# A change to a kernel

A Trainium2 kernel in raw Bass for eight cores. Each change is traced through the code before it is run; then its result is given, and at the end why.

## The inputs

From the reference program:

~~~python
kernel_name = 'mk_prb_d1_jaxref_2048_5848e3'
def setup_inputs(seed: int = 0):
    np.random.seed(seed)
    _w = jnp.asarray
    def _L0_attn_setup():
        import jax, jax.numpy as jnp
        import numpy as np
        HIDDEN = 2048
        NUM_HEADS = 16
        HEAD_DIM = HIDDEN // NUM_HEADS
        SCALE = HEAD_DIM ** (-0.5)
        key = jax.random.key(seed)
        ks = jax.random.split(key, 5)
        B, S = (2, 2048)
        init = HIDDEN ** (-0.5)
        return {'hidden_states': jax.random.normal(ks[0], (B, S, HIDDEN), dtype=jnp.float32), 'Wq': jax.random.normal(ks[1], (HIDDEN, HIDDEN), dtype=jnp.float32) * init, 'Wk': jax.random.normal(ks[2], (HIDDEN, HIDDEN), dtype=jnp.float32) * init, 'Wv': jax.random.normal(ks[3], (HIDDEN, HIDDEN), dtype=jnp.float32) * init, 'Wo': jax.random.normal(ks[4], (HIDDEN, HIDDEN), dtype=jnp.float32) * init}
    _L0_attn_in = _L0_attn_setup()
    def _L0_ffn_setup():
        import jax, jax.numpy as jnp
        import numpy as np
        B_, S, D = (4, 4096, 2048)
        OUT = 2048
        E, R = (8, 16)
        ALPHA = 32.0
        SCALING = ALPHA / R
        key = jax.random.key(seed)
        ks = jax.random.split(key, 6)
        x = jax.random.normal(ks[0], (B_, S, D), dtype=jnp.float32)
        W_base = jax.random.normal(ks[1], (OUT, D), dtype=jnp.float32) * D ** (-0.5)
        b_base = jax.random.normal(ks[2], (OUT,), dtype=jnp.float32) * 0.01
        router_W = jax.random.normal(ks[3], (E, D), dtype=jnp.float32) * D ** (-0.5)
        A = jax.random.normal(ks[4], (E, R, D), dtype=jnp.float32) * D ** (-0.5)
        Bw = jax.random.normal(ks[5], (E, OUT, R), dtype=jnp.float32) * 0.02
        return {'x': x, 'W_base': W_base, 'b_base': b_base, 'router_W': router_W, 'A': A, 'Bw': Bw}
    _L0_ffn_in = _L0_ffn_setup()
    _d = {
        "L0_attn_hidden_states": _L0_attn_in["hidden_states"],
        "L0_attn_Wq": _L0_attn_in["Wq"],
        "L0_attn_Wk": _L0_attn_in["Wk"],
        "L0_attn_Wv": _L0_attn_in["Wv"],
        "L0_attn_Wo": _L0_attn_in["Wo"],
        "L0_ffn_W_base": _L0_ffn_in["W_base"],
        "L0_ffn_b_base": _L0_ffn_in["b_base"],
        "L0_ffn_router_W": _L0_ffn_in["router_W"],
        "L0_ffn_A": _L0_ffn_in["A"],
        "L0_ffn_Bw": _L0_ffn_in["Bw"],
    }
    _x0 = _d["L0_attn_hidden_states"]
    _d["L0_attn_hidden_states"] = jax.random.normal(jax.random.fold_in(jax.random.key(seed), 1), (4, 2048, 2048), dtype=_x0.dtype)
    del _x0
    return _d
~~~

## The kernel

This version passes the check below. Parts that the changes do not touch are left out, as marked.

~~~python
import numpy as np
import ml_dtypes
import concourse.bass as bass
import concourse.mybir as mybir
from contextlib import ExitStack
from concourse.bass_utils import run_bass_kernel_spmd
F32 = mybir.dt.float32
BF16 = mybir.dt.bfloat16
AF = mybir.ActivationFunctionType
ALU = mybir.AluOpType
AX = mybir.AxisListType
D = 2048
S = 2048
SO = 1024
H = 16
E = 8
R = 16
NC_ = 16
TW = 256
NX = S // TW
XT = NC_ * TW
NT = S // 128
ER = E * R
AW = ER + E
WC = NC_ * 128
SCALE = 128.0 ** -0.5
SHIFT = -24.0
EPS = 1e-5
LAG = 3
NP = 5
SPLIT = (0, 1, 2, 3)
BY_ROW = (5, 6, 7)
PRO = (("V", 0), ("V", 1), ("V", 2), ("V", 3), ("K", 0), ("Q", 0), ("V", 4), ("V", 5), ("V", 6), ("V", 7), ("K", 1),
       ("Q", 1), ("V", 8), ("V", 9), ("V", 10), ("V", 11), ("K", 2), ("V", 12), ("V", 13))
def pro_evicted(m):
    n = sum(kind == "V" for kind, _ in PRO[:m + 1])
    return n, m + 1 - n
def slot_units(h):
    if h == 0:
        return [("K", 0, 16), ("K", 1, 16), ("S", 7, 1), ("K", 2, 16), ("V0", 14, 16), ("V0", 15, 16), ("K0", 3, 16),
                ("Q", 0, 16), ("Q", 1, 16), ("K", 3, 16)] + [("V", i, 16) for i in range(4)]
    if h < 15:
        units = [("K", s, 16) for s in range(4)] + [("Q", s, 16) for s in range(2)]
        if h < 12:
            units += [("V", 4 * (h % 4) + i, 16) for i in range(4)]
        return units
    return [("A", t, 4) for t in range(8)] + [("B", 0, 16), ("T", 0, 2), ("B", 1, 16)]
def ticks_after(h, t):
    total = sum(u[2] for u in slot_units(h))
    steps = 15 if 12 <= h < 15 else 16
    return min(total, -(-total * (t + 1) // steps))
def units_ending(h, t):
    out, at = [], 0
    before = ticks_after(h, t - 1) if t > 0 else 0
    for i, u in enumerate(slot_units(h)):
        at += u[2]
        if before < at <= ticks_after(h, t):
            out.append(i)
    return out
UNITS_BEFORE = [sum(len([u for u in slot_units(k) if u[0] != "B"]) for k in range(h)) for h in range(16)]
def unit_done(h, kind, idx):
    return UNITS_BEFORE[h] + [u[:2] for u in slot_units(h)].index((kind, idx)) + 1
def kq_done(h):
    return unit_done(h, "K", 3) if h == 0 else unit_done(h, "Q", 1)
def means_before(i):
    return i + sum(k < i for k in SPLIT)
def turn(h, t):
    return 16 * h + t + max(h - 1, 0) + (1 if h >= 1 and t >= 2 else 0)
def sum_turn(h):
    return 16 * (h + 1) + 2 + h if h < 15 else turn(15, 15) + 1
def build():
    nc = bass.Bass("TRN2", target_bir_lowering=False)
    x_d = nc.dram_tensor("x", [NX, 128, XT], F32, kind="ExternalInput").ap()
    wq_d = nc.dram_tensor("wq", [H, 128, WC], F32, kind="ExternalInput").ap()
    wk_d = nc.dram_tensor("wk", [H, 128, WC], F32, kind="ExternalInput").ap()
    wv_d = nc.dram_tensor("wv", [4, 4, 128, WC], F32, kind="ExternalInput").ap()
    wo_d = nc.dram_tensor("wo", [NC_, 128, WC], F32, kind="ExternalInput").ap()
    wb_d = nc.dram_tensor("wb", [NC_, 128, WC], F32, kind="ExternalInput").ap()
    aw_d = nc.dram_tensor("aw", [128, NC_ * AW], F32, kind="ExternalInput").ap()
    bw_d = nc.dram_tensor("bw", [ER, D], F32, kind="ExternalInput").ap()
    bb_d = nc.dram_tensor("bb", [128, NC_], F32, kind="ExternalInput").ap()
    eye_d = nc.dram_tensor("eye", [128, 128], BF16, kind="ExternalInput").ap()
    xt_d = nc.dram_tensor("xt", [len(BY_ROW), 128, 2, D], F32, kind="ExternalInput").ap()
    y_d = nc.dram_tensor("y", [D, SO], F32, kind="ExternalOutput").ap()
    with ExitStack() as top:
        EC = top.enter_context
        def sb(name, shape, dt):
            return EC(nc.sbuf_tensor(name, shape, dt))
# ... lines 89 to 103 left out
        ones_s = sb("ones_s", [128, 128], BF16)
# ... lines 105 to 111 left out
        dm_s = sb("dm_s", [128, TW], BF16)
        dr_s = sb("dr_s", [128, TW], BF16)
# ... lines 114 to 122 left out
        mb_s = scr[:, 6 * TW:8 * TW]
        rb_s = scr[:, 8 * TW:16 * TW]
        xt_s = (attn_s[:, 12 * 1024:16 * 1024], attn_s[:, XT:2 * XT])
        stg_s = v_s[:, 0:NT * 512].bitcast(F32)
        P0 = EC(nc.psum_tensor("P0", [128, 1024], F32))
        P1 = EC(nc.psum_tensor("P1", [128, 1024], F32))
        PAV = EC(nc.psum_tensor("PAV", [128, 1024], F32))
        PPJ = EC(nc.psum_tensor("PPJ", [128, 1024], F32))
        PS = (P0, P1)
        def bank(b):
            return (P0, P1, PAV, PPJ)[b // 2][:, (b % 2) * 512:(b % 2 + 1) * 512]
        def pro_psum(m):
            return bank(4 + (m + 1) % 4)
        def sem(name):
            return EC(nc.semaphore(name))
        d_x = [sem(f"d_x{i}") for i in range(2 * NX)]
        d_xt = [sem(f"d_xt{i}") for i in range(len(BY_ROW))]
        d_wv = [sem(f"d_wv{i}") for i in range(4)]
        d_wk = [sem(f"d_wk{i}") for i in range(2)]
        d_wq = [sem(f"d_wq{i}") for i in range(2)]
        d_wo = [sem(f"d_wo{i}") for i in range(8)]
        d_xr = [sem(f"d_xr{i}") for i in range(4)]
        d_y = [sem(f"d_y{i}") for i in range(4)]
        d_aw, d_bw, d_bb, d_eye = (sem(n) for n in ("d_aw", "d_bw", "d_bb", "d_eye"))
        s_bn, s_mv, s_dm, s_dr, s_c2, a_lt, a_rt, a_ac, a_mv = (
            sem(n) for n in ("s_bn", "s_mv", "s_dm", "s_dr", "s_c2", "a_lt", "a_rt", "a_ac", "a_mv"))
        s_const, s_mp, s_mean, s_cen, s_sp, s_r, s_kq, s_xn, s_ev, s_rt, s_coll, s_norm, s_y = (
            sem(n) for n in ("s_const", "s_mp", "s_mean", "s_cen", "s_sp", "s_r", "s_kq", "s_xn", "s_ev", "s_rt",
                             "s_coll", "s_norm", "s_y"))
        a_warm, a_sq, a_ln, a_rstd, a_ev, a_turn, a_rec = (
            sem(n) for n in ("a_warm", "a_sq", "a_ln", "a_rstd", "a_ev", "a_turn", "a_rec"))
        t_m1, t_m2, t_s1, t_s2, t_r, t_pro, t_unit, t_sc, t_av, t_sum, t_base, t_y = (
            sem(n) for n in ("t_m1", "t_m2", "t_s1", "t_s2", "t_r", "t_pro", "t_unit", "t_sc", "t_av", "t_sum",
                             "t_base", "t_y"))
        xn4 = xn_s[:].rearrange("p (t c k) -> p t c k", c=NC_, k=TW)
        def xslice(c, s):
            if s < 2:
                return xn_s[:, 2 * s * XT:(2 * s + 2) * XT].rearrange("p (t c k) -> p t c k", c=NC_, k=128)[:, :, c, :]
            return xn4[:, 2 * s:2 * s + 2, c, :]
        def pair(buf, o, c):
            return buf[:, o:o + XT].rearrange("p (t c k) -> p t c k", c=NC_, k=128)[:, :, c, :]
        def xtok(c, t):
            if t // 2 in SPLIT:
                o = t * (XT // 2) + c * 128
                return xn_s[:, o:o + 128]
            o = (t // 2) * XT + c * TW + (t % 2) * 128
            return xn_s[:, o:o + 128]
        def two(ap, s=0):
            return ap.rearrange("p (a b) -> p a b", b=128 if s < 2 else TW)
        def wslot(i):
            return w_s[:, i * WC:(i + 1) * WC]
        def wk(h, c):
            return wslot(4 + 2 * (h % 2))[:, c * 128:(c + 1) * 128]
        def wq(h, c):
            return wslot(5 + 2 * (h % 2))[:, c * 128:(c + 1) * 128]
        def wv(c):
            return w_s[:, c * 512:(c + 1) * 512]
        def kbuf(h):
            return k_s[:, (h % 2) * S:(h % 2 + 1) * S]
        def qbuf(h):
            return q_s[:, (h % 2) * SO:(h % 2 + 1) * SO]
        def vbuf(g, t):
            o = ((g % 2) * NT + t) * 512
            return v_s[:, o:o + 512]
        def pbuf(i):
            return p_s[:, (i % NP) * SO:(i % NP + 1) * SO]
        def sumbuf(h):
            return sum_s[:, (h % 2) * SO:(h % 2 + 1) * SO]
        def ybank(u):
            return bank(((6, 7), (0, 1), (2, 3), (4, 5))[u // 2 % 4][u % 2])
        def xres(u):
            return stg_s[:, (u % 4) * 512:(u % 4 + 1) * 512]
        def yout(u):
            return stg_s[:, (4 + u % 4) * 512:(5 + u % 4) * 512]
        block = EC(nc.Block())
        @block.sync
        def _(e):
            e.dma_start(out=eye_s[:], in_=eye_d).then_inc(d_eye, 16)
            e.dma_start(out=bb_s[:], in_=bb_d).then_inc(d_bb, 16)
            for u in range(32):
# ... lines 203 to 207 left out
                for i in range(2):
                    src = x_d[2 * s + i].rearrange("p (h w) -> p h w", h=2)[:, :, j * 128:(j + 1) * 128]
                    dst = xres(u)[:, i * TW:(i + 1) * TW].rearrange("p (h k) -> p h k", h=2)
                    e.dma_start(out=dst, in_=src).then_inc(d_xr[u % 4], 16)
        @block.gpsimd
        def _(e):
            def load_x(i):
                for half in range(2):
                    o = i * XT + half * (XT // 2)
                    e.dma_start(out=xn_s[:, o:o + XT // 2], in_=x_d[i, :, half * (XT // 2):(half + 1) * (XT // 2)]
                                ).then_inc(d_x[2 * i + half], 16)
            def load_wv(g):
                for part in range(4):
                    e.dma_start(out=wslot(part), in_=wv_d[g, part]).then_inc(d_wv[part], 16)
            def load_wkq(h):
                e.dma_start(out=wslot(4 + 2 * (h % 2)), in_=wk_d[h]).then_inc(d_wk[h % 2], 16)
                e.dma_start(out=wslot(5 + 2 * (h % 2)), in_=wq_d[h]).then_inc(d_wq[h % 2], 16)
            def load_wo(n):
                src = (wb_d, wo_d)[n % 2][n // 2]
                e.dma_start(out=wslot(n % 8), in_=src).then_inc(d_wo[n % 8], 16)
# ... lines 228 to 270 left out
        def _(e):
# ... lines 272 to 277 left out
            def xchunks(i, half):
                o = i * XT + half * (XT // 2)
                if i in SPLIT:
                    return xn_s[:, o:o + XT // 2].rearrange("p (c k) -> p c k", k=128)
                return xn_s[:, o:o + XT // 2].rearrange("p (c k) -> p c k", k=TW)
            def rows(buf, i):
                return buf[:, i * TW:(i + 1) * TW].unsqueeze(1).to_broadcast([128, NC_ // 2, TW])
            def token_rows(buf, t, n):
                return buf[:, t * 128:(t + 1) * 128].unsqueeze(1).to_broadcast([128, n, 128])
            def token_parts(t):
                e.wait_ge(t_m1, t - 3)
                if t >= 5:
                    e.wait_ge(t_m2, t)
                e.tensor_copy(mp_s[:, 0:128], bank(0)[:, 0:128]).then_inc(s_mp, 1)
                e.wait_ge(s_mp, 2 * (t - 4) + 1)
                e.tensor_sub(mp_s[:, TW:TW + 128], bank(0)[:, 0:128], mp_s[:, 0:128]).then_inc(s_mp, 1)
            def mean_parts(i):
                e.wait_ge(t_m1, 5)
                e.wait_ge(t_m2, means_before(i))
                e.tensor_copy(mp_s[:, 0:TW], bank(0)[:, 0:TW]).then_inc(s_mp, 1)
                e.wait_ge(s_mp, 9)
                e.tensor_sub(mp_s[:, TW:2 * TW], bank(0)[:, 0:TW], mp_s[:, 0:TW]).then_inc(s_mp, 1)
            def centre(i):
                e.wait_ge(t_m2, means_before(i) + 1)
                e.wait_ge(s_cen, 2 * i)
                e.tensor_copy(mb_s[:, (i % 2) * TW:(i % 2 + 1) * TW], bank(1)[:, 0:TW]).then_inc(s_mean, 1)
                e.wait_ge(s_mean, means_before(i) + 1)
                for half in range(2):
                    if i in BY_ROW:
                        e.wait_ge(d_x[2 * i + half], 16)
                    e.tensor_sub(xchunks(i, half), xchunks(i, half), rows(mb_s, i % 2)).then_inc(s_cen, 1)
            def centre_tokens(t):
                e.wait_ge(t_m2, t + 1)
                if t >= 4:
                    e.wait_ge(s_cen, t - 3)
                e.tensor_copy(mb_s[:, (t % 4) * 128:(t % 4 + 1) * 128], bank(1)[:, 0:128]).then_inc(s_mean, 1)
                e.wait_ge(s_mean, t + 1)
                for k in range(2):
                    o = t * (XT // 2) + k * (XT // 4)
                    part = xn_s[:, o:o + XT // 4].rearrange("p (c k) -> p c k", k=128)
                    e.tensor_sub(part, part, token_rows(mb_s, t % 4, 8)).then_inc(s_cen if k else s_c2, 1)
            def square_parts(i):
                e.wait_ge(t_s1, i + 1)
                if i >= 1:
                    e.wait_ge(t_s2, i)
                e.tensor_copy(sp_s[:, 0:TW], bank(2)[:, 0:TW]).then_inc(s_sp, 1)
                e.wait_ge(s_sp, 2 * i + 1)
                e.tensor_sub(sp_s[:, TW:2 * TW], bank(2)[:, 0:TW], sp_s[:, 0:TW]).then_inc(s_sp, 1)
            def by_token(i):
                e.wait_ge(t_r, i + 1)
                e.tensor_copy(r_s[:, 2 * i:2 * i + 2], bank(3)[:, TW:TW + 2]).then_inc(s_r, 1)
            def row_moments(i, k):
                n = BY_ROW.index(i)
                if k == 0:
                    e.wait_ge(d_xt[n], 16)
                if n >= 1:
                    e.wait_ge(s_mv, 2 * n)
                for j in range(4):
                    e.bn_stats(out=bn_s[:, (4 * k + j) * 6:(4 * k + j + 1) * 6],
                               in_=xt_s[n % 2][:, k * D + j * 512:k * D + (j + 1) * 512]).then_inc(s_bn, 1)
                e.wait_ge(s_bn, 8 * n + 4 * k + 4)
                o = 2 * (2 * n + k)
                e.bn_aggr(out=mv_s[:, o:o + 2], in_=bn_s[:, 24 * k:24 * k + 24]).then_inc(s_mv, 1)
            def diagonals(i):
                n = BY_ROW.index(i)
                e.wait_ge(d_eye, 16)
                e.wait_ge(s_mv, 2 * n + 1 if i == 7 else 2 * n + 2)
                if i == 7:
                    e.wait_ge(a_mv, 1)
                if n >= 1:
                    e.wait_ge(t_s2, i)
                for k in range(2):
                    o = 2 * (2 * n + k)
                    e.tensor_scalar(dm_s[:, k * 128:(k + 1) * 128], eye_s[:], mv_s[:, o:o + 1], 1.0,
                                    ALU.mult, ALU.mult).then_inc(s_dm, 1)
                e.wait_ge(a_rt, n + 1)
                for k in range(2):
                    e.tensor_scalar(dr_s[:, k * 128:(k + 1) * 128], eye_s[:], r_s[:, 2 * i + k:2 * i + k + 1], 1.0,
                                    ALU.mult, ALU.mult).then_inc(s_dr, 1)
            def evict_kq(kind, s):
                m = PRO.index((kind, s))
                e.wait_ge(t_pro, m + 1)
                e.wait_ge(a_rstd, 2 * s + 2)
                dst = kbuf(0) if kind == "K" else qbuf(0)
                e.tensor_mul(dst[:, s * 512:(s + 1) * 512], pro_psum(m), rb_s[:, s * 512:(s + 1) * 512]
                             ).then_inc(s_kq, 1)
            def scale(i, halves=(0, 1)):
                if i < 6:
                    e.wait_ge(t_pro, (6, 6, 12, 12, 17, 17)[i])
                else:
                    e.wait_ge(t_unit, unit_done(0, "K0", 3))
                if i < 7:
                    e.wait_ge(a_rstd, i + 1)
                else:
                    e.wait_ge(s_ev, unit_done(0, "S", 7))
                if i not in BY_ROW:
                    e.wait_ge(a_sq, 2 * i + 2)
                e.wait_ge(s_cen, 2 * i + 2)
                for half in halves:
                    by = token_rows(rb_s, 2 * i + half, NC_) if i in SPLIT else rows(rb_s, i)
                    e.tensor_mul(xchunks(i, half), xchunks(i, half), by).then_inc(s_xn, 1)
            centre_tokens(0)
            centre_tokens(1)
            centre_tokens(2)
            square_parts(0)
            centre_tokens(3)
            by_token(0)
# ... lines 385 to 406 left out
            evict_kq("K", 1)
            by_token(3)
            square_parts(4)
            row_moments(5, 1)
            evict_kq("Q", 1)
            diagonals(5)
            centre(5)
            by_token(4)
            row_moments(6, 0)
            row_moments(6, 1)
            diagonals(6)
            centre(6)
            row_moments(7, 0)
            evict_kq("K", 2)
            scale(2)
            scale(3)
            diagonals(7)
            scale(4)
            scale(5)
            def collapse(g):
                h, t = g // 16, g % 16
                e.wait_ge(a_turn, turn(h, t) + 1)
                if t == 0:
                    if h >= 2:
                        e.wait_ge(t_sum, h - 1)
                    e.tensor_copy(sumbuf(h), pbuf(g)).then_inc(s_coll, 1)
                else:
                    e.wait_ge(s_coll, g)
                    e.tensor_add(sumbuf(h), sumbuf(h), pbuf(g)).then_inc(s_coll, 1)
            def normalise(h):
                e.wait_ge(a_rec, h + 1)
                e.wait_ge(t_av, 16 * (h + 1))
                e.tensor_mul(attn_s[:, h * SO:(h + 1) * SO], PAV[:], rec_s[:]).then_inc(s_norm, 1)
            def evict(h, i):
                kind, idx, _ = slot_units(h)[i]
                n = UNITS_BEFORE[h] + (8 if kind == "T" else i)
                src = bank(7 if kind == "T" else 6 + n % 2)
                e.wait_ge(t_unit, n + 1)
                if kind == "K":
                    e.wait_ge(t_sc, 16 * h)
                    e.tensor_copy(kbuf(h + 1)[:, idx * 512:(idx + 1) * 512], src).then_inc(s_ev, 1)
                if kind == "Q":
                    e.wait_ge(t_sc, 16 * h)
                    e.tensor_copy(qbuf(h + 1)[:, idx * 512:(idx + 1) * 512], src).then_inc(s_ev, 1)
                if kind == "V":
                    g = h // 4 + 1
                    if g >= 2:
                        e.wait_ge(t_av, 64 * (g - 1))
                    e.tensor_copy(vbuf(g, idx), src).then_inc(s_ev, 1)
                if kind == "A":
                    mk = mk_s[:, idx * E:(idx + 1) * E]
                    e.reduce_max(mx_s[:, idx:idx + 1], src[:, ER:AW], axis=AX.X).then_inc(s_rt, 1)
                    e.wait_ge(s_rt, 2 * idx + 1)
                    e.tensor_scalar(mk, src[:, ER:AW], mx_s[:, idx:idx + 1], 2.0,
                                    ALU.is_equal, ALU.mult).then_inc(s_rt, 1)
                    e.wait_ge(s_rt, 2 * idx + 2)
                    e.tensor_mul(hm_s[:, idx * 128:(idx + 1) * 128].rearrange("p (a b) -> p a b", b=R),
                                 src[:, 0:ER].rearrange("p (a b) -> p a b", b=R),
                                 mk.unsqueeze(2).to_broadcast([128, E, R])).then_inc(s_ev, 1)
                if kind == "T":
                    e.tensor_copy(ht_s[:], src.bitcast(BF16)).then_inc(s_ev, 1)
                if kind == "S":
                    e.wait_ge(s_cen, 14)
                    e.tensor_copy(mb_s[:, TW:2 * TW], src[:, 0:TW]).then_inc(s_mean, 1)
                    e.tensor_copy(rb_s[:, 7 * TW:8 * TW], src[:, TW:2 * TW]).then_inc(s_ev, 1)
                    e.wait_ge(s_mean, means_before(NX))
                    for half in range(2):
                        e.wait_ge(d_x[14 + half], 16)
                        e.tensor_sub(xchunks(7, half), xchunks(7, half), rows(mb_s, 1)).then_inc(s_cen, 1)
                if kind == "V0":
                    e.wait_ge(a_rt, 3)
                    e.tensor_scalar(vbuf(0, idx), src, r_s[:, idx:idx + 1], 1.0, ALU.mult, ALU.mult).then_inc(s_ev, 1)
                if kind == "K0":
                    e.wait_ge(a_rstd, 7)
                    e.wait_ge(s_ev, unit_done(0, "S", 7))
                    e.tensor_mul(kbuf(0)[:, 3 * 512:4 * 512], src, rb_s[:, 3 * 512:4 * 512]).then_inc(s_ev, 1)
            for h in range(H):
                for t in range(16):
                    if h + t > 0:
                        collapse(16 * h + t - 1)
                    if h == 0 and t in (7, 8):
                        scale(t - 1)
                    for i in units_ending(h, t):
                        if slot_units(h)[i][0] != "B":
                            evict(h, i)
                    if h >= 1 and t == 2:
                        normalise(h - 1)
            collapse(255)
            normalise(15)
            e.wait_ge(d_bb, 16)
            for u in range(31):
                j = u // 2
                e.wait_ge(t_y, u + 1)
                e.wait_ge(d_xr[u % 4], 32 * (u // 4 + 1))
                if u >= 4:
                    e.wait_ge(d_y[u % 4], 16 * (u // 4))
                e.scalar_tensor_tensor(yout(u), ybank(u), bb_s[:, j:j + 1], xres(u),
                                       ALU.add, ALU.add).then_inc(s_y, 1)
# ... lines 505 to 513 left out
        def _(e):
            e.wait_ge(s_const, 1)
            e.activation(warm_s[:], c_s[:, 2:3], AF.Exp, bias=c_s[:, 2:3]).then_inc(a_warm, 1)
            def square(i, half):
                e.wait_ge(s_cen, 2 * i + half + 1)
                if i >= 2:
                    e.wait_ge(t_s1, i - 1)
                o, q = i * XT + half * (XT // 2), (i % 2) * XT + half * (XT // 2)
                e.activation(sq_s[:, q:q + XT // 2], xn_s[:, o:o + XT // 2], AF.Square,
                             bias=c_s[:, 2:3]).then_inc(a_sq, 1)
            def rstd(i):
                e.wait_ge(t_s2, i + 1)
                if i >= 1:
                    e.wait_ge(a_rstd, i)
                e.activation(ln_s, bank(3)[:, 0:TW], AF.Ln, bias=c_s[:, 1:2]).then_inc(a_ln, 1)
                e.wait_ge(a_ln, i + 1)
                e.activation(rb_s[:, i * TW:(i + 1) * TW], ln_s, AF.Exp, bias=c_s[:, 2:3],
                             scale=-0.5).then_inc(a_rstd, 1)
            def last_row_moments():
                rows, o = xt_s[0][:, D:2 * D], 2 * (2 * 2 + 1)
                e.wait_ge(d_xt[2], 16)
                e.activation(rows, rows, AF.Copy, accum_out=ac_s[:, 0:1]).then_inc(a_ac, 1)
                e.wait_ge(a_ac, 1)
                e.activation(mv_s[:, o:o + 1], ac_s[:, 0:1], AF.Copy, scale=1.0 / D).then_inc(a_ac, 1)
                e.activation(ac_s[:, 1:2], ac_s[:, 0:1], AF.Copy, scale=-1.0 / D).then_inc(a_ac, 1)
                e.wait_ge(a_ac, 3)
                e.activation(rows, rows, AF.Square, bias=ac_s[:, 1:2], accum_out=ac_s[:, 2:3]).then_inc(a_ac, 1)
                e.wait_ge(a_ac, 4)
                e.activation(mv_s[:, o + 1:o + 2], ac_s[:, 2:3], AF.Copy, scale=1.0 / D).then_inc(a_mv, 1)
            def row_rstd(i):
                n = BY_ROW.index(i)
                e.wait_ge(s_mv, 2 * n + 1 if i == 7 else 2 * n + 2)
                if i == 7:
                    e.wait_ge(a_mv, 1)
                if n >= 1:
                    e.wait_ge(a_rt, n)
                e.activation(lt_s[:], mv_s[:, 4 * n:4 * n + 4].rearrange("p (k v) -> p k v", v=2)[:, :, 1], AF.Ln,
                             bias=c_s[:, 1:2]).then_inc(a_lt, 1)
                e.wait_ge(a_lt, n + 1)
                e.activation(r_s[:, 2 * i:2 * i + 2], lt_s[:], AF.Exp, bias=c_s[:, 2:3], scale=-0.5).then_inc(a_rt, 1)
            def spread_rstd(i):
                e.wait_ge(t_s2, i + 1)
                e.activation(rb_s[:, i * TW:(i + 1) * TW], bank(2)[:, 0:TW], AF.Copy).then_inc(a_rstd, 1)
            def evict_v(*tiles):
                for t in tiles:
                    m = PRO.index(("V", t))
                    e.wait_ge(t_pro, m + 1)
                    if t // 2 not in BY_ROW:
                        e.wait_ge(s_r, t // 2 + 1)
                    else:
                        e.wait_ge(a_rt, BY_ROW.index(t // 2) + 1)
                    e.activation(vbuf(0, t), pro_psum(m), AF.Copy, scale=r_s[:, t:t + 1]).then_inc(a_ev, 1)
            for i in range(2):
                square(i, 0)
# ... lines 568 to 575 left out
            evict_v(4, 5)
            square(4, 0)
            rstd(3)
            square(4, 1)
            evict_v(6, 7)
            row_rstd(5)
            rstd(4)
            spread_rstd(5)
            evict_v(8, 9, 10)
            row_rstd(6)
            evict_v(11)
            spread_rstd(6)
            last_row_moments()
            evict_v(12, 13)
            row_rstd(7)
            def recip(h):
                e.wait_ge(t_sum, h + 1)
                if h >= 1:
                    e.wait_ge(s_norm, h)
                e.activation(rec_s[:], PS[sum_turn(h) % 2][:], AF.Ln, bias=c_s[:, 2:3]).then_inc(a_turn, 1)
                e.wait_ge(a_turn, sum_turn(h) + 1)
                e.activation(rec_s[:], rec_s[:], AF.Exp, bias=c_s[:, 2:3], scale=-1.0).then_inc(a_rec, 1)
            for h in range(H):
                for t in range(16):
                    g = 16 * h + t
                    e.wait_ge(t_sc, g + 1)
# ... lines 602 to 604 left out
                    e.activation(pbuf(g), PS[turn(h, t) % 2][:], AF.Exp, bias=c_s[:, 0:1],
                                 scale=SCALE).then_inc(a_turn, 1)
                    if h >= 1 and t == 1:
                        recip(h - 1)
# ... lines 609 to 619 left out
            for i in range(4):
                e.wait_ge(d_y[i], 16 * (9 if i == 3 else 8))
        @block.tensor
        def _(e):
            e.wait_ge(s_const, 1)
            def quarter(out, c):
                return out[32 * (c % 4):32 * (c % 4) + 32, 0:TW]
            def spin(n):
                for _ in range(n):
                    e.matmul(bank(0)[:, 0:128], lhsT=ones_s[:], rhs=ones_s[:], start=True, stop=True)
            def mean_tokens(t):
                if t >= 1:
                    e.wait_ge(s_mean, t)
                e.wait_ge(d_x[t], 16)
                for c in range(NC_):
                    last = e.matmul(bank(1)[:, 0:128], lhsT=mean_s[:], rhs=xtok(c, t),
                                    start=(c == 0), stop=(c == NC_ - 1))
                last.then_inc(t_m2, 1)
            def token_parts(t):
                e.wait_ge(d_x[t], 16)
                if t >= 5:
                    e.wait_ge(s_mp, 2 * (t - 4))
                for c in range(NC_):
                    last = e.matmul(quarter(bank(0), c)[:, 0:128], lhsT=mean_s[:, 0:32], rhs=xtok(c, t),
                                    start=(c < 4), stop=(c >= NC_ - 4), tile_position=(0, 32 * (c % 4)))
                last.then_inc(t_m1, 1)
            def token_mean(t):
                e.wait_ge(s_mean, t)
                for k in range(2):
                    e.wait_ge(s_mp, 2 * (t - 4) + k + 1)
                    last = e.matmul(bank(1)[:, 0:128], lhsT=comb_s[:], rhs=mp_s[:, k * TW:k * TW + 128],
                                    start=(k == 0), stop=(k == 1))
                last.then_inc(t_m2, 1)
            def mean_parts(i):
                e.wait_ge(s_mp, 8)
                for c in range(NC_):
                    if c % 8 == 0:
                        e.wait_ge(d_x[2 * i + c // 8], 16)
                    last = e.matmul(quarter(bank(0), c), lhsT=mean_s[:, 0:32], rhs=xn4[:, i, c, :],
                                    start=(c < 4), stop=(c >= NC_ - 4), tile_position=(0, 32 * (c % 4)))
                last.then_inc(t_m1, 1)
            def mean(i):
                e.wait_ge(s_mean, means_before(i))
                for k in range(2):
                    e.wait_ge(s_mp, 8 + k + 1)
                    last = e.matmul(bank(1)[:, 0:TW], lhsT=comb_s[:], rhs=mp_s[:, k * TW:(k + 1) * TW],
                                    start=(k == 0), stop=(k == 1))
                last.then_inc(t_m2, 1)
            def square_parts(i):
                if i >= 1:
                    e.wait_ge(s_sp, 2 * i)
                for c in range(NC_):
                    if c % 8 == 0:
                        e.wait_ge(a_sq, 2 * i + (2 if i in SPLIT else c // 8 + 1))
                    o = (i % 2) * XT + c * TW
                    out, src = quarter(bank(2), c), sq_s[:, o:o + TW]
                    if i in SPLIT:
                        out, src = out.rearrange("p (a b) -> p a b", b=128), pair(sq_s, (i % 2) * XT, c)
                    last = e.matmul(out, lhsT=mean_s[:, 0:32], rhs=src,
                                    start=(c < 4), stop=(c >= NC_ - 4), tile_position=(0, 32 * (c % 4)))
                last.then_inc(t_s1, 1)
            def variance(i):
                if i >= 1:
                    e.wait_ge(a_ln, i)
                    e.wait_ge(s_r, i)
                for k in range(2):
                    e.wait_ge(s_sp, 2 * i + k + 1)
                    last = e.matmul(bank(3)[:, 0:TW], lhsT=comb_s[:], rhs=sp_s[:, k * TW:(k + 1) * TW],
                                    start=(k == 0), stop=(k == 1))
                last.then_inc(t_s2, 1)
            def by_token(i):
                e.wait_ge(a_rstd, i + 1)
                for k in range(2):
                    o = i * TW + k * 128
                    last = e.matmul(bank(3)[:, TW + k:TW + k + 1], lhsT=rb_s[0:1, o:o + 128], rhs=ones_s[0:1, 0:1],
                                    start=True, stop=True)
                last.then_inc(t_r, 1)
            def spread_mean(i):
                n = BY_ROW.index(i)
                e.wait_ge(s_mean, means_before(i))
                e.wait_ge(s_dm, 2 * n + 2)
                e.matmul(bank(1)[:, 0:TW], lhsT=ones_s[:], rhs=dm_s[:], start=True, stop=True).then_inc(t_m2, 1)
            def spread_dev(i):
                n = BY_ROW.index(i)
                if n == 0:
                    e.wait_ge(s_sp, 10)
                else:
                    e.wait_ge(a_rstd, i)
                e.wait_ge(s_dr, 2 * n + 2)
                e.matmul(bank(2)[:, 0:TW], lhsT=ones_s[:], rhs=dr_s[:], start=True, stop=True).then_inc(t_s2, 1)
            def pro_bank(m):
                if m >= 4:
                    v, kq = pro_evicted(m - 4)
                    if PRO[m - 4][0] == "V":
                        e.wait_ge(a_ev, v)
                    else:
                        e.wait_ge(s_kq, kq)
                return pro_psum(m)
            def pro_v(t):
                out = pro_bank(PRO.index(("V", t)))
                for c in range(NC_):
                    if t // 2 in SPLIT and c == 0:
                        e.wait_ge(s_c2, t + 1)
                    if t // 2 in SPLIT and c == 8:
                        e.wait_ge(s_cen, t + 1)
                    if t // 2 not in SPLIT and c % 8 == 0:
                        e.wait_ge(s_cen, 2 * (t // 2) + c // 8 + 1)
                    last = e.matmul(out, lhsT=xtok(c, t), rhs=wv(c), start=(c == 0), stop=(c == NC_ - 1))
                    if c == NC_ - 1:
# ... lines 729 to 731 left out
            def pro_kq(kind, s):
                out = pro_bank(PRO.index((kind, s)))
                e.wait_ge(s_cen, 4 * s + 4)
                w = wk if kind == "K" else wq
                for c in range(NC_):
                    last = e.matmul(two(out, s), lhsT=w(0, c), rhs=xslice(c, s), start=(c == 0), stop=(c == NC_ - 1))
                    if c == NC_ - 1:
                        last.then_inc(t_pro, 1)
                    if c % 4 == 3 and c < NC_ - 1:
                        yield
            def quarters(unit, n):
                for _ in range(n):
                    next(unit)
            def rest(unit):
                for _ in unit:
                    pass
            outs = [pro_bank(t) for t in range(4)]
            def v_part(t, part):
                e.wait_ge(d_wv[part], 16)
                if part < 2:
                    e.wait_ge(s_c2, t + 1)
                else:
                    e.wait_ge(s_cen, t + 1)
                for c in range(4 * part, 4 * part + 4):
                    last = e.matmul(outs[t], lhsT=xtok(c, t), rhs=wv(c), start=(c == 0), stop=(c == NC_ - 1))
                if part == 3:
                    last.then_inc(t_pro, 1)
            mean_tokens(0)
            spin(10)
            mean_tokens(1)
            spin(24)
            v_part(0, 0)
            v_part(1, 0)
            spin(16)
            mean_tokens(2)
            square_parts(0)
            v_part(2, 0)
            variance(0)
            mean_tokens(3)
            by_token(0)
            spin(8)
            v_part(3, 0)
            for t in range(4):
                v_part(t, 1)
            square_parts(1)
            for t in range(4):
                v_part(t, 2)
            variance(1)
            for t in range(4):
                v_part(t, 3)
            e.wait_ge(d_wk[0], 16)
            rest(pro_kq("K", 0))
            e.wait_ge(d_wq[0], 16)
            unit = pro_kq("Q", 0)
            by_token(1)
            token_parts(4)
            quarters(unit, 2)
# ... lines 789 to 841 left out
            rest(pro_v(12))
            rest(pro_v(13))
            def base(j, s, out):
                n = 2 * j
                e.wait_ge(d_wo[n % 8], 16 * (n // 8 + 1))
                for c in range(NC_):
                    last = e.matmul(two(out, s), lhsT=wslot(n % 8)[:, c * 128:(c + 1) * 128], rhs=xslice(c, s),
                                    start=(c == 0), stop=False)
                    if c == NC_ - 1 and s == 1:
                        last.then_inc(t_base, 1)
                    yield
            def fill(h):
                for i, (kind, idx, _) in enumerate(slot_units(h)):
                    n = UNITS_BEFORE[h] + (8 if kind == "T" else i)
                    if kind == "B":
                        e.wait_ge(s_ev, UNITS_BEFORE[15] + 7 + 2 * idx)
                        yield from base(0, idx, ybank(idx))
                        continue
                    out = bank(7 if kind == "T" else 6 + n % 2)
                    if n < 2:
                        e.wait_ge(a_ev, pro_evicted(len(PRO) - 2 + n)[0])
                    else:
                        e.wait_ge(s_ev, n - 1)
                    if kind == "K":
                        if idx == 0:
                            e.wait_ge(d_wk[(h + 1) % 2], 16 * ((h + 1) // 2 + 1))
                        if h == 0:
                            e.wait_ge(s_xn, 4 * idx + 4)
                        for c in range(NC_):
                            last = e.matmul(two(out, idx), lhsT=wk(h + 1, c), rhs=xslice(c, idx),
                                            start=(c == 0), stop=(c == NC_ - 1))
                            if c == NC_ - 1:
                                last.then_inc(t_unit, 1)
                            yield
                    if kind == "Q":
                        if idx == 0:
                            e.wait_ge(d_wq[(h + 1) % 2], 16 * ((h + 1) // 2 + 1))
                        for c in range(NC_):
                            last = e.matmul(two(out, idx), lhsT=wq(h + 1, c), rhs=xslice(c, idx),
                                            start=(c == 0), stop=(c == NC_ - 1))
                            if c == NC_ - 1:
                                last.then_inc(t_unit, 1)
                            yield
                    if kind == "V":
                        for c in range(NC_):
# ... lines 887 to 889 left out
                            if c == NC_ - 1:
                                last.then_inc(t_unit, 1)
                            yield
                    if kind == "A":
                        if idx == 0:
                            e.wait_ge(d_aw, 16)
                        for c in range(NC_):
                            last = e.matmul(out[:, 0:AW], lhsT=xtok(c, idx), rhs=aw_s[:, c * AW:(c + 1) * AW],
                                            start=(c == 0), stop=(c == NC_ - 1))
                            if c == NC_ - 1:
                                last.then_inc(t_unit, 1)
                            if c % 4 == 3:
                                yield
                    if kind == "S":
                        e.wait_ge(s_dm, 6)
                        e.matmul(out[:, 0:TW], lhsT=ones_s[:], rhs=dm_s[:], start=True, stop=True)
                        e.wait_ge(s_dr, 6)
                        e.matmul(out[:, TW:2 * TW], lhsT=ones_s[:], rhs=dr_s[:], start=True, stop=True
                                 ).then_inc(t_unit, 1)
                        yield
                    if kind == "V0":
                        for c in range(NC_):
                            if c % 8 == 0:
                                e.wait_ge(s_cen, 15 + c // 8)
                            last = e.matmul(out, lhsT=xtok(c, idx), rhs=wv(c), start=(c == 0), stop=(c == NC_ - 1))
                            if c == NC_ - 1:
                                last.then_inc(t_unit, 1)
                            yield
                    if kind == "K0":
                        for c in range(NC_):
                            last = e.matmul(two(out, idx), lhsT=wk(0, c), rhs=xslice(c, idx),
                                            start=(c == 0), stop=(c == NC_ - 1))
                            if c == NC_ - 1:
                                last.then_inc(t_unit, 1)
                            yield
                    if kind == "T":
                        e.wait_ge(d_eye, 16)
                        e.wait_ge(s_ev, UNITS_BEFORE[15] + 8)
                        for t in range(8):
                            last = e.transpose(out.bitcast(BF16)[:, t * 128:(t + 1) * 128],
                                               hm_s[:, t * 128:(t + 1) * 128], eye_s[:])
                            if t == 7:
                                last.then_inc(t_unit, 1)
                            if t % 4 == 3:
                                yield
            def scores(h, t):
                if t == 0:
                    if h == 0:
                        e.wait_ge(s_kq, 4)
                        e.wait_ge(s_mean, means_before(7))
                    else:
                        e.wait_ge(s_ev, kq_done(h - 1))
                if h == 0 and t == 8:
                    e.wait_ge(s_kq, 5)
                if h == 0 and t == 12:
                    e.wait_ge(s_ev, unit_done(0, "K0", 3))
                if turn(h, t) == 1:
                    e.wait_ge(s_r, 5)
# ... lines 948 to 950 left out
                for s in range(2):
                    last = e.matmul(PS[turn(h, t) % 2][:, s * 512:(s + 1) * 512],
                                    lhsT=kbuf(h)[:, t * 128:(t + 1) * 128], rhs=qbuf(h)[:, s * 512:(s + 1) * 512],
                                    start=True, stop=True)
                last.then_inc(t_sc, 1)
            def weighted(g):
                h, t = g // 16, g % 16
                e.wait_ge(a_turn, turn(h, t) + 1)
                if t == 0:
                    if h == 0:
                        e.wait_ge(a_ev, 14)
                        e.wait_ge(s_kq, 5)
                    else:
                        e.wait_ge(s_norm, h)
                        if h % 4 == 0:
                            e.wait_ge(s_ev, UNITS_BEFORE[h])
                if h == 0 and t >= 14:
                    e.wait_ge(s_ev, unit_done(0, "V0", t))
                for s in range(2):
                    last = e.matmul(PAV[:, s * 512:(s + 1) * 512],
                                    lhsT=vbuf(h // 4, t)[:, (h % 4) * 128:(h % 4 + 1) * 128],
                                    rhs=pbuf(g)[:, s * 512:(s + 1) * 512], start=(t == 0), stop=(t == 15))
                last.then_inc(t_av, 1)
            def row_sums(h):
                e.wait_ge(s_coll, 16 * (h + 1))
                e.wait_ge(a_turn, sum_turn(h) - 1)
                for s in range(2):
                    last = e.matmul(PS[sum_turn(h) % 2][:, s * 512:(s + 1) * 512], lhsT=ones_s[:],
                                    rhs=sumbuf(h)[:, s * 512:(s + 1) * 512], start=True, stop=True)
                last.then_inc(t_sum, 1)
# ... lines 981 to 1038 left out
def _heads(w):
    w = np.asarray(w, np.float32).reshape(NC_, 128, NC_, 128)
    return np.ascontiguousarray(w.transpose(0, 3, 2, 1)).reshape(NC_, 128, WC)
def kernel(L0_attn_hidden_states, L0_attn_Wq, L0_attn_Wk, L0_attn_Wv,
# ... lines 1043 to 1045 left out
    B = x.shape[0]
# ... lines 1047 to 1061 left out
    for core in range(2 * B):
# ... lines 1063 to 1075 left out
    for core in range(2 * B):
# ... lines 1077 to 1080 left out
~~~

## The check

Each version is built for the chip and then run in the instruction-level simulator with its race detector on. The run must end, and the outputs must be finite and agree with the reference within bounds. A version can fail by a data race, a semaphore race, a deadlock, NaN or inf, wrong values, a read of memory that it has not written, or a refusal by the build. The simulator fills memory that was never written with NaN and refuses most reads of bytes that still belong to an earlier tile. The race detector takes semaphore waits and drains, with what follows from them, as order. Queue order serves between TensorE's matmuls and transposes, except in the row-tile case below; on another engine it does not order a compute instruction's write after an earlier compute instruction's read, whatever the distance. It also counts as data races, when nothing orders them, two engines on one PSUM bank and 32-partition quadrant, reads included; two matmuls from different row tiles of one tiling mode into one bank and quadrant; and two Pool instructions in which different Q7 cores both read or both write the same 16 partitions, the cores being counted from each operand's start partition. A wait on an engine's compute instruction covers its earlier compute instructions. Most reads of SBUF or PSUM bytes last written under another tensor's name are refused, padding included.

## Change 1, to the kernel above

~~~diff
--- before.py
+++ after.py
@@ -57,9 +57,11 @@
         if before < at <= ticks_after(h, t):
             out.append(i)
     return out
-UNITS_BEFORE = [sum(len([u for u in slot_units(k) if u[0] != "B"]) for k in range(h)) for h in range(16)]
+def counted(h):
+    return [u[:2] for u in slot_units(h) if u[0] not in "BS"]
+UNITS_BEFORE = [sum(len(counted(k)) for k in range(h)) for h in range(16)]
 def unit_done(h, kind, idx):
-    return UNITS_BEFORE[h] + [u[:2] for u in slot_units(h)].index((kind, idx)) + 1
+    return UNITS_BEFORE[h] + counted(h).index((kind, idx)) + 1
 def kq_done(h):
     return unit_done(h, "K", 3) if h == 0 else unit_done(h, "Q", 1)
 def means_before(i):
@@ -144,8 +146,8 @@
         d_xr = [sem(f"d_xr{i}") for i in range(4)]
         d_y = [sem(f"d_y{i}") for i in range(4)]
         d_aw, d_bw, d_bb, d_eye = (sem(n) for n in ("d_aw", "d_bw", "d_bb", "d_eye"))
-        s_bn, s_mv, s_dm, s_dr, s_c2, a_lt, a_rt, a_ac, a_mv = (
-            sem(n) for n in ("s_bn", "s_mv", "s_dm", "s_dr", "s_c2", "a_lt", "a_rt", "a_ac", "a_mv"))
+        s_bn, s_mv, s_dm, s_dr, s_c2, s_rb, a_lt, a_rt, a_ac, a_mv = (
+            sem(n) for n in ("s_bn", "s_mv", "s_dm", "s_dr", "s_c2", "s_rb", "a_lt", "a_rt", "a_ac", "a_mv"))
         s_const, s_mp, s_mean, s_cen, s_sp, s_r, s_kq, s_xn, s_ev, s_rt, s_coll, s_norm, s_y = (
             sem(n) for n in ("s_const", "s_mp", "s_mean", "s_cen", "s_sp", "s_r", "s_kq", "s_xn", "s_ev", "s_rt",
                              "s_coll", "s_norm", "s_y"))
@@ -369,7 +371,7 @@
                 if i < 7:
                     e.wait_ge(a_rstd, i + 1)
                 else:
-                    e.wait_ge(s_ev, unit_done(0, "S", 7))
+                    e.wait_ge(s_rb, 1)
                 if i not in BY_ROW:
                     e.wait_ge(a_sq, 2 * i + 2)
                 e.wait_ge(s_cen, 2 * i + 2)
@@ -416,13 +418,12 @@
             row_moments(6, 1)
             diagonals(6)
             centre(6)
-            row_moments(7, 0)
-            evict_kq("K", 2)
             scale(2)
             scale(3)
+            evict_kq("K", 2)
+            row_moments(7, 0)
+            scale(4)
             diagonals(7)
-            scale(4)
-            scale(5)
             def collapse(g):
                 h, t = g // 16, g % 16
                 e.wait_ge(a_turn, turn(h, t) + 1)
@@ -439,7 +440,18 @@
                 e.tensor_mul(attn_s[:, h * SO:(h + 1) * SO], PAV[:], rec_s[:]).then_inc(s_norm, 1)
             def evict(h, i):
                 kind, idx, _ = slot_units(h)[i]
-                n = UNITS_BEFORE[h] + (8 if kind == "T" else i)
+                if kind == "S":
+                    e.wait_ge(t_m2, means_before(NX))
+                    e.wait_ge(s_cen, 14)
+                    e.tensor_copy(mb_s[:, TW:2 * TW], bank(4)[:, 0:TW]).then_inc(s_mean, 1)
+                    e.wait_ge(t_s2, NX)
+                    e.tensor_copy(rb_s[:, 7 * TW:8 * TW], bank(4)[:, TW:2 * TW]).then_inc(s_rb, 1)
+                    e.wait_ge(s_mean, means_before(NX))
+                    for half in range(2):
+                        e.wait_ge(d_x[14 + half], 16)
+                        e.tensor_sub(xchunks(7, half), xchunks(7, half), rows(mb_s, 1)).then_inc(s_cen, 1)
+                    return
+                n = unit_done(h, kind, idx) - 1
                 src = bank(7 if kind == "T" else 6 + n % 2)
                 e.wait_ge(t_unit, n + 1)
                 if kind == "K":
@@ -465,20 +477,12 @@
                                  mk.unsqueeze(2).to_broadcast([128, E, R])).then_inc(s_ev, 1)
                 if kind == "T":
                     e.tensor_copy(ht_s[:], src.bitcast(BF16)).then_inc(s_ev, 1)
-                if kind == "S":
-                    e.wait_ge(s_cen, 14)
-                    e.tensor_copy(mb_s[:, TW:2 * TW], src[:, 0:TW]).then_inc(s_mean, 1)
-                    e.tensor_copy(rb_s[:, 7 * TW:8 * TW], src[:, TW:2 * TW]).then_inc(s_ev, 1)
-                    e.wait_ge(s_mean, means_before(NX))
-                    for half in range(2):
-                        e.wait_ge(d_x[14 + half], 16)
-                        e.tensor_sub(xchunks(7, half), xchunks(7, half), rows(mb_s, 1)).then_inc(s_cen, 1)
                 if kind == "V0":
                     e.wait_ge(a_rt, 3)
                     e.tensor_scalar(vbuf(0, idx), src, r_s[:, idx:idx + 1], 1.0, ALU.mult, ALU.mult).then_inc(s_ev, 1)
                 if kind == "K0":
                     e.wait_ge(a_rstd, 7)
-                    e.wait_ge(s_ev, unit_done(0, "S", 7))
+                    e.wait_ge(s_rb, 1)
                     e.tensor_mul(kbuf(0)[:, 3 * 512:4 * 512], src, rb_s[:, 3 * 512:4 * 512]).then_inc(s_ev, 1)
             for h in range(H):
                 for t in range(16):
@@ -489,6 +493,8 @@
                     for i in units_ending(h, t):
                         if slot_units(h)[i][0] != "B":
                             evict(h, i)
+                    if h == 0 and t == 1:
+                        scale(5)
                     if h >= 1 and t == 2:
                         normalise(h - 1)
             collapse(255)
@@ -585,8 +591,9 @@
             row_rstd(6)
             evict_v(11)
             spread_rstd(6)
+            evict_v(12)
             last_row_moments()
-            evict_v(12, 13)
+            evict_v(13)
             row_rstd(7)
             def recip(h):
                 e.wait_ge(t_sum, h + 1)
@@ -766,13 +773,13 @@
             mean_tokens(2)
             square_parts(0)
             v_part(2, 0)
+            mean_tokens(3)
             variance(0)
-            mean_tokens(3)
-            by_token(0)
             spin(8)
             v_part(3, 0)
             for t in range(4):
                 v_part(t, 1)
+            by_token(0)
             square_parts(1)
             for t in range(4):
                 v_part(t, 2)
@@ -851,12 +858,22 @@
                         last.then_inc(t_base, 1)
                     yield
             def fill(h):
-                for i, (kind, idx, _) in enumerate(slot_units(h)):
-                    n = UNITS_BEFORE[h] + (8 if kind == "T" else i)
+                for kind, idx, _ in slot_units(h):
+                    if kind == "S":
+                        e.wait_ge(a_ev, 12)
+                        e.wait_ge(s_dm, 6)
+                        e.matmul(bank(4)[:, 0:TW], lhsT=ones_s[:], rhs=dm_s[:], start=True, stop=True
+                                 ).then_inc(t_m2, 1)
+                        e.wait_ge(s_dr, 6)
+                        e.matmul(bank(4)[:, TW:2 * TW], lhsT=ones_s[:], rhs=dr_s[:], start=True, stop=True
+                                 ).then_inc(t_s2, 1)
+                        yield
+                        continue
                     if kind == "B":
                         e.wait_ge(s_ev, UNITS_BEFORE[15] + 7 + 2 * idx)
                         yield from base(0, idx, ybank(idx))
                         continue
+                    n = unit_done(h, kind, idx) - 1
                     out = bank(7 if kind == "T" else 6 + n % 2)
                     if n < 2:
                         e.wait_ge(a_ev, pro_evicted(len(PRO) - 2 + n)[0])
@@ -900,13 +917,6 @@
                                 last.then_inc(t_unit, 1)
                             if c % 4 == 3:
                                 yield
-                    if kind == "S":
-                        e.wait_ge(s_dm, 6)
-                        e.matmul(out[:, 0:TW], lhsT=ones_s[:], rhs=dm_s[:], start=True, stop=True)
-                        e.wait_ge(s_dr, 6)
-                        e.matmul(out[:, TW:2 * TW], lhsT=ones_s[:], rhs=dr_s[:], start=True, stop=True
-                                 ).then_inc(t_unit, 1)
-                        yield
                     if kind == "V0":
                         for c in range(NC_):
                             if c % 8 == 0:
@@ -960,6 +970,7 @@
                     if h == 0:
                         e.wait_ge(a_ev, 14)
                         e.wait_ge(s_kq, 5)
+                        e.wait_ge(s_rb, 1)
                     else:
                         e.wait_ge(s_norm, h)
                         if h % 4 == 0:
~~~

### Trace

1. The hunks, in diff order.
- `counted(h)` drops "B" and "S"; `UNITS_BEFORE` and `unit_done` are rebuilt on it.
- New semaphore `s_rb`; `scale(7)` waits on it.
- Vector prologue reorder: `scale(2)`, `scale(3)`, K2 eviction, `row_moments(7, 0)`, `scale(4)`, `diagonals(7)`; `scale(5)` moves to h=0, t=1.
- Vector `evict`: "S" now reads bank 4 behind `t_m2`/`t_s2`; other kinds use `n = unit_done(h, kind, idx) - 1`.
- K0 eviction waits on `s_rb`.
- Scalar: `evict_v(12)` goes before `last_row_moments()`.
- Tensor prologue: `mean_tokens(3)` goes before `variance(0)`; `by_token(0)` goes after the part-1 V matmuls.
- Tensor `fill`: "S" writes bank 4 behind `a_ev` 12; n comes from `unit_done`.
- `weighted(0)` waits `s_rb` 1.

2. Count arithmetic. Head 0 has 14 units with S, so `counted(0)` has 13. Heads 1 to 11 have 10 each (110), and heads 12 to 14 have 6 each (18). `UNITS_BEFORE[1]` goes from 14 to 13, and `UNITS_BEFORE[15]` from 142 to 141. S no longer increments `t_unit` or `s_ev`, so the counts match: head 0 ends with `s_ev` = 13. `("K0", 3)` and `("K", 3)` are distinct keys, so `index` finds the right one, and `kq_done(0)` = 9. For T, `counted(15).index` = 8, the former constant. The totals agree, but the parity of n changes from the fourth unit of head 0 onward, and banks are chosen by `6 + n % 2`.

3. S on bank 4. Who owned bank 4 last? `pro_psum(m) = bank(4 + (m + 1) % 4)` gives bank 4 to m = 3, 7, 11, 15. m = 15 is V11, the twelfth V, and `e.wait_ge(a_ev, 12)` covers its eviction. Who writes it next? `weighted(0)` writes PAV, after `s_rb` 1; that increment sits on the second Vector read, and a wait covers the earlier instructions of that engine. The two S matmuls write columns 0 to 255 and 256 to 511. The second one's `start=True` clears bits but not data, as the Trainium skill says of first_mm, so the first result survives. However, Vector copies columns 0 to 255 after `t_m2` alone. Can that read overlap the second matmul in the same bank and quadrants? That matmul waits only `s_dr` 6, which Vector raised in `diagonals(7)`, before this copy. So nothing orders the copy against the second matmul: `t_m2` fires on the first matmul, Vector may read bank 4, and TensorE writes columns 256 to 511 of bank 4. The check counts two engines on one PSUM bank and quadrant as a data race, disjoint columns included. Previously both reads came after one `t_unit`, on the second matmul.

4. Does another wait stand between? The Vector lines are `e.wait_ge(t_m2, means_before(NX))`, `e.wait_ge(s_cen, 14)`, then the copy. `means_before(8)` = 8 + 4 = 12, and the twelfth `t_m2` increment is the first S matmul. `s_cen` 14 comes from `centre(6)`, earlier on Vector itself. The `t_s2` wait comes after the copy. None covers the second matmul, so the suspicion holds: a bank conflict with no order.

5. The semaphore counts of S. `t_s2`: `variance` for 0 to 4, `spread_dev` for 5 and 6, then S gives 8 = NX. `s_mean` reaches 12 with this copy. `diagonals(7)` waits `t_s2` 7, reached before S. No value is short.

6. Prologue reorders: do they close a cycle? `mean_tokens(3)` waits `s_mean` 3, from `centre_tokens(2)`, which needs only `t_m2` 3. `square_parts(0)` on Vector needs `t_s1` 1, issued before. `v_part(t, 1)` needs `s_c2` up to 4, from `centre_tokens(3)`, which stands before Vector's `by_token(0)`. `variance(1)` waits `s_r` 1, and Tensor's `by_token(0)` still precedes it. Part of the Scalar and Vector prologue is left out, but no printed wait is circular.

7. Moved scales. K unit 1 waits `s_xn` 8, given by scales 0 to 3. K unit 2 waits 12, which needs `scale(5)`. Head 0 totals 209 ticks: 14 by t=0, 27 by t=1, 40 by t=2. K unit 0 ends at tick 16, S is tick 33, and K unit 2 starts at 34. Vector runs `scale(5)` at t=1, before evicting S at t=2, and needs only `t_pro` 17, `a_rstd` 6 and `s_cen` 12. No deadlock shows. `evict_v(12)` before `last_row_moments()` needs `t_pro` 18 from V12, which waits on `a_ev` 11 for m = 14, already past.

8. The far end, with the parity of step 2. Head 15, old: A0 at n = 142 in bank 6, A6 at 148 in bank 6, A7 at 149 in bank 7. New: A0 at n = 141 in bank 7, A6 at 147 in bank 7, A7 at 148 in bank 6. B0 follows A7 in `fill`: `e.wait_ge(s_ev, UNITS_BEFORE[15] + 7 + 2 * idx)` waits for 148, the eviction of A6, then `base(0, 0, ybank(0))` writes bank 6 with `start=True`. The eviction of A7 out of bank 6 raises `s_ev` to 149. So does B0 overwrite A7 before Vector has read it?

9. Head 15 has 66 ticks, 33 of them by t=7. A7 ends at tick 32 and B0's first matmul is tick 33, in the same slot. Its other wait is `d_wo[0]`, a weight load. Vector evicts A7 at t=7 after `t_unit` 149, with `reduce_max`, `tensor_scalar` and `tensor_mul` all reading bank 6. Nothing printed orders those reads before B0. The interleave loop is left out, but the wait in `fill` is one too low for the bank now used, and only T, later, waits for `s_ev` 149. This is a second unordered pair, and it would also destroy A7's values.

10. T and B1. T is forced to bank 7, whose last tenant is now A6; it waits `s_ev` 149, which covers that. B1 in bank 7 waits 150, the eviction of T. These hold.

11. Weighing. Both finds are PSUM accesses by TensorE and Vector with no order between them. The copy of S in head 0 comes first in the run; B0 against A7 follows from the parity shift, with an off-by-one wait on every schedule. Lost A7 values would come later than the race report. The forecast is a data race on a PSUM bank.

Verdict before the run: it fails with a data race (chance of passing: 4 in 100).

### Result

The version failed with a data race.

~~~text
PsumBankConflict: PSUM bank conflict (core 0): DVE READ(PAV) and the earlier PE WRITE(PAV) both use PSUM bank 4, partitions 0-31, and nothing orders them: the earlier instruction is PE instruction #660 and engine DVE is only synchronized with PE instructions through #659.
Prior Instruction I-4072 :  PE Matmult out=[dt.float32@PAV_set+256:[[1024, 128], [1, 256]]] in=[dt.bfloat16@dr_s_set:[[256, 128], [1, 256]], dt.bfloat16@ones_s_set:[[128, 128], [1, 128]]] start_tensor_calc=True stop_tensor_calc=True tile_size=(128, 128) tile_position=(0, 0)  update:S[t_s2]++1
Current Instruction I-553 : DVE TensorCopy out=[dt.bfloat16@attn_s_set+9984:[[16384, 128], [1, 256]]] in=[dt.float32@PAV_set:[[1024, 128], [1, 256]]]  update:S[s_mean]++1
~~~

## Trying a fix

Steps 3 and 4 found it: PE #660 is the second S matmul, the `t_s2` one, while `t_m2` carries DVE only through #659. The `t_s2` wait must precede both bank 4 reads. Steps 8 and 9 found the slip's sibling: B0 needs `s_ev` 149.

~~~diff
--- before.py
+++ after.py
@@ -443,7 +443,7 @@
                 if kind == "S":
                     e.wait_ge(t_m2, means_before(NX))
+                    e.wait_ge(t_s2, NX)
                     e.wait_ge(s_cen, 14)
                     e.tensor_copy(mb_s[:, TW:2 * TW], bank(4)[:, 0:TW]).then_inc(s_mean, 1)
-                    e.wait_ge(t_s2, NX)
                     e.tensor_copy(rb_s[:, 7 * TW:8 * TW], bank(4)[:, TW:2 * TW]).then_inc(s_rb, 1)
                     e.wait_ge(s_mean, means_before(NX))
@@ -871,5 +871,5 @@
                         continue
                     if kind == "B":
-                        e.wait_ge(s_ev, UNITS_BEFORE[15] + 7 + 2 * idx)
+                        e.wait_ge(s_ev, UNITS_BEFORE[15] + 8 + idx)
                         yield from base(0, idx, ybank(idx))
                         continue
~~~

Both S reads now follow the second matmul. That matmul needs only `s_dr` 6 from the earlier `diagonals(7)`, so no cycle appears. B0 waits for 149, the eviction of A7, and B1 still for 150, the eviction of T; A7's matmuls precede B0 on TensorE. What remains is the left-out code: a load or interleave line that rests on the old counts, or a wait that makes B0 circular. Chance of passing: 85 in 100.

The patched version passed the check.

The pass confirms that waiting for both S matmuls orders the bank 4 reads; the patched version was not run on a chip. This cures the race and gives up only an overlap of copy and matmul that was not allowed. The B0 hunk ran in the same try, and no run had reported its fault, so it is not proven alone. Waiting for `t_s2` in place of `t_m2` would also serve, since the second matmul follows the first.

## Why change 1 failed

The deciding rule is the check's: two engines on one PSUM bank and 32-partition quadrant need an order, even at disjoint columns. Before the change a single `t_unit`, raised by the second matmul, stood before both copies.

For B0 the rule is that a new writer of a bank waits until its last tenant has been read. With S counted, that tenant was A6, which the old wait covered.

A chip can be harmed. The Trainium skill's PSUM page states that a TensorE write and a VectorE read overlapping on one bank and quadrant raise `PSUM_COLLISION`, and that the reader mostly gets wrong data. Whether these two overlap in time on silicon was not run.

The trace in hindsight. Step 3 decided it, and step 4 held that no other wait covers the second matmul; the failing run reported that pair.

Step 7 is false in "which waits on `a_ev` 11 for m = 14". V12 is m = 17, so `pro_bank` looks at m = 13, which is V9, and waits for `a_ev` 10. Its conclusion still holds.

Steps 8 and 9 recount correctly. The failing run stopped before head 15, so it neither showed nor ruled out that fault. The patched version raises B0's wait to 149, which covers A7, and leaves B1's at 150.

Step 6 rested partly on left-out prologue lines, as it states.

To carry over. When one completion count for several matmuls in a PSUM bank is split into one per matmul, check that every read by another engine in the same 32-partition quadrants is ordered against every one of those matmuls, not only against the one that wrote the columns it reads: the read waits for the last matmul, or each later matmul waits for the read. When a unit leaves a numbered sequence, recheck every bank chosen by parity against fixed wait offsets.
